# Conditioned sequence model with linear attention layers around state-space scan layers

A Trainium2 kernel in raw Bass, and a series of changes to it. Each change is traced through the code, then its result is given.

The kernel runs eight sequences of 512 tokens by 256 channels through attention layers 0 and 3 and state-space layers 1 and 2, with one hand-written instruction stream per engine. Each scan is 64 units, and each of the four compute engines interleaves its share of the units with chains named `setup`, `attention`, `before`, `tail` and `after`, all paced by the same stage tables. The tensor engine fills the PSUM banks `pb` and `att_banks`, while the scalar and vector engines read them and, with the Pool engine, which works in SBUF, produce the decays, injections, scans and gates. Order between engines comes from semaphores: `pb_full` and `pb_taken` (`pa_full` and `pa_taken` for attention) count fills and reads of each bank, and `fill_at` turns a place in `PREP_FILLS`, `TAIL_FILLS` or `POST_FILLS` into its bank and the number of fills counted before it, from which the waits are made.

## The inputs

The reference program's inputs, by name, type and shape:

~~~text
x: float32 [8, 512, 256]
cond_2048: float32 [8, 512]
itok_S_0_1023: int32 [512]
mask_BxS_ik0: int32 [8, 512]
mask_BxSx1_fk1: float32 [8, 512, 1]
L0_cond_norm_scale: float32 [256]
L0_cond_norm_bias: float32 [256]
L0_cond_Wq: float32 [256, 256]
L0_cond_bq: float32 [256]
L0_cond_Wk: float32 [256, 256]
L0_cond_bk: float32 [256]
L0_cond_Wv: float32 [256, 256]
L0_cond_bv: float32 [256]
L0_cond_film_emb_W: float32 [512, 512]
L0_cond_film_emb_b: float32 [512]
L0_cond_film_norm_scale: float32 [256]
L0_cond_film_norm_bias: float32 [256]
L0_cond_film_out_W: float32 [256, 256]
L0_cond_film_out_b: float32 [256]
L1_cond_ln_g: float32 [256]
L1_cond_ln_b: float32 [256]
L1_cond_ada_w: float32 [768, 512]
L1_cond_ada_b: float32 [768]
L1_cond_in_proj_w: float32 [1024, 256]
L1_cond_conv_w: float32 [512, 4]
L1_cond_conv_b: float32 [512]
L1_cond_x_proj_w: float32 [96, 512]
L1_cond_dt_proj_w: float32 [512, 64]
L1_cond_dt_proj_b: float32 [512]
L1_cond_A_log: float32 [512, 16]
L1_cond_D_param: float32 [512]
L1_cond_out_proj_w: float32 [256, 512]
L2_cond_W_ada: float32 [512, 768]
L2_cond_b_ada: float32 [768]
L2_cond_gamma: float32 [256]
L2_cond_beta: float32 [256]
L2_cond_W_in: float32 [256, 1024]
L2_cond_conv_w: float32 [512, 1, 4]
L2_cond_conv_b: float32 [512]
L2_cond_W_xp: float32 [512, 96]
L2_cond_W_dt: float32 [64, 512]
L2_cond_b_dt: float32 [512]
L2_cond_A_log: float32 [512, 16]
L2_cond_D_param: float32 [512]
L2_cond_W_out: float32 [512, 256]
L3_cond_ln_w: float32 [256]
L3_cond_ln_b: float32 [256]
L3_cond_Wq: float32 [256, 256]
L3_cond_bq: float32 [256]
L3_cond_Wk: float32 [256, 256]
L3_cond_bk: float32 [256]
L3_cond_Wv: float32 [256, 256]
L3_cond_bv: float32 [256]
L3_cond_W_emb: float32 [512, 512]
L3_cond_b_emb: float32 [512]
L3_cond_ln2_w: float32 [256]
L3_cond_ln2_b: float32 [256]
L3_cond_W_out: float32 [256, 256]
L3_cond_b_out: float32 [256]
~~~

## The kernel

This version passes the check below. Parts that the changes do not touch are left out, as marked.

~~~python
from contextlib import ExitStack
import concourse.bass as bass
from concourse import mybir
P = 128
B, T, D = 8, 512, 256
TT, DC = T // P, D // P
DI, CH, N = 512, 4, 16
DTR, TAPS = 64, 4
E = 512
EC = E // P
NB = 2 * N
EPS = 1e-5
MASKED = -1e30
HEADS = (16, 8)
ATT, SSM = (0, 3), (1, 2)
HALVES = 2
HC = CH // HALVES
HALF_UNITS = HC * N
UNITS = HALVES * HALF_UNITS
SCANS = 2 * B
PAIRS = B // 2
SLOTS = 4
BANK_LEAD, DECAY_LEAD, WEIGHT_LAG, SUM_LAG = 2, 2, 2, 4
BANKS, DECAYS, STATES, ROWS = 3, 4, 20, 4
INJECT_LEAD = 3
QUAD = 4
FOLDS = ((0, 1), (3, 4))
FOLD_LAG = 2
FOLDED_LAG = 12
BESIDE, SPREAD = 0, 1
KINDS = (BESIDE, SPREAD) * 7 + (SPREAD, SPREAD)
TAIL_UNITS, POST_END, PREP_END = 3, {1: 24, 2: 26}, 60
SETUP_UNITS, FIRST_PREP, FIRST_ATT = (-147, -63), (-78, -22), (-70, 32)
ATT_UNITS = ((32, 92), (93, 154), (154, 218), (218, 281))
ALU = mybir.AluOpType
ACT = mybir.ActivationFunctionType
AX = mybir.AxisListType.X
F32, BF16, I32 = mybir.dt.float32, mybir.dt.bfloat16, mybir.dt.int32
ATT_PACK = (("wq", DC * D), ("wk", DC * D), ("wv", DC * D), ("wo", DC * D),
            ("norm_g", DC), ("norm_b", DC), ("film_g", DC), ("film_b", DC), ("emb_b", 2 * DC), ("heads", P))
SSM_PACK = (("w_in", DC * 2 * DI), ("w_x", CH * (DTR + NB)), ("w_dt", DI), ("w_out", CH * D), ("conv_w", CH * TAPS),
            ("conv_b", CH), ("dt_b", CH), ("a_log", CH * N), ("d_skip", CH),
            ("norm_g", DC), ("norm_b", DC), ("ada_b", 3 * DC))
PIECES = 3
CONST_PACK = (("ident", P), ("token", TT), ("cond", EC * B), ("ones", P), ("pick", PIECES))
def columns(pack):
    at, out = 0, {}
    for name, n in pack:
        out[name] = (at, at + n)
        at += n
    return out, at
MOD_AT = {0: 0, 3: 2 * DC + TT, 1: 4 * DC + 2 * TT, 2: 6 * DC + 2 * TT}
MODS = 8 * DC + 2 * TT
GATES_AT = 64
ATT_NAMES = ("lead", "norm", "root", "xn", "turn0", "xT0", "turn1", "xT1", "k0", "kmax0", "kexp0", "k1", "kmax1",
             "kexp1", "q0", "qsub0", "qexp0", "q1", "qsub1", "qexp1", "v0", "vkeep0", "v1", "vkeep1", "kT0", "knat0",
             "kT1", "knat1", "qT0", "qcopy0", "qT1", "qcopy1", "mix", "matt", "y0", "ys0", "y1", "ys1", "ynorm",
             "yroot", "yn", "yT0", "hid0", "act0", "yT1", "hid1", "act1", "out0", "res0", "out1", "res1", "done")
PREP_NAMES = ("norm", "root", "xn", "turn", "xT", "x01", "xc01", "cv01", "th01", "u01", "x23", "xc23", "cv23", "th23",
              "u23", "xp", "dtr", "dt01", "soft", "z01", "zt01", "z23", "zt23", "last")
POST_NAMES = ("lead", "spread", "gw", "out0", "out1", "res", "gather0", "gather1", "add")
TAIL_NAMES = ("dt23", "soft", "mul")
SETUP_NAMES = ("c0", "m0", "neg", "c1", "m1", "perm", "c2", "m2", "c3", "m3", "gates", "mg")
def by_name(names, durations):
    return {kind: dict(zip(names, times, strict=True)) for kind, times in durations.items()}
ATT_STAGES = by_name(ATT_NAMES, {
    "first": (12, 8, 14, 7, 19, 9, 24, 3, 9, 0, 20, 0, 1, 2, 5, 2, 6, 1, 10, 7, 20, 10, 6, 12, 17, 2, 3, 0, 7, 0, 9,
              5, 6, 12, 0, 6, 4, 18, 13, 10, 5, 7, 2, 8, 0, 0, 0, 6, 3, 4, 4, 10),
    "second": (0, 0, 7, 0, 1, 1, 2, 0, 2, 0, 13, 2, 6, 0, 3, 0, 2, 7, 2, 9, 1, 4, 3, 1, 3, 2, 18, 6, 1, 8, 1, 2, 1, 3,
               0, 1, 7, 0, 3, 3, 3, 3, 3, 1, 0, 2, 0, 3, 0, 5, 5, 3),
    "A": (9, 0, 2, 2, 3, 0, 3, 0, 1, 3, 4, 3, 0, 6, 1, 0, 7, 0, 4, 2, 2, 8, 0, 3, 2, 1, 1, 0, 1, 4, 0, 2, 2, 0, 6, 2,
          5, 2, 3, 0, 9, 0, 2, 3, 4, 4, 0, 4, 1, 5, 2, 2),
    "B": (10, 0, 1, 12, 0, 1, 0, 3, 2, 2, 2, 5, 1, 7, 1, 0, 7, 7, 2, 2, 2, 8, 4, 1, 3, 2, 0, 2, 2, 4, 0, 1, 3, 0, 7,
          4, 4, 2, 0, 2, 3, 0, 3, 0, 1, 5, 1, 4, 0, 5, 0, 2),
    "C": (3, 2, 0, 6, 3, 3, 1, 0, 2, 0, 2, 6, 0, 5, 2, 1, 4, 7, 0, 1, 0, 8, 0, 4, 1, 2, 3, 3, 0, 3, 4, 2, 2, 1, 4, 2,
          3, 4, 2, 0, 8, 0, 4, 6, 1, 2, 4, 1, 0, 7, 2, 0),
    "D": (5, 0, 2, 3, 5, 6, 0, 0, 1, 0, 2, 4, 1, 2, 11, 2, 4, 1, 2, 2, 6, 5, 0, 4, 2, 4, 0, 1, 4, 3, 6, 4, 0, 0, 4, 1,
          5, 4, 3, 3, 4, 2, 1, 0, 3, 3, 1, 4, 0, 6, 0, 1),
    "last": (1, 1, 9, 0, 38, 0, 14, 2, 8, 3, 24, 30, 6, 4, 5, 13, 8, 10, 13, 12, 4, 12, 28, 0, 13, 26, 7, 23, 3, 2, 9,
             24, 0, 2, 2, 5, 13, 6, 8, 14, 6, 5, 0, 1, 7, 2, 1, 20, 4, 12, 11, 7),
})
PREP_STAGES = by_name(PREP_NAMES, {
    "first": (10, 0, 6, 1, 4, 4, 4, 0, 0, 4, 2, 4, 4, 14, 0, 3, 9, 6, 9, 6, 0, 7, 1, 0),
    0: (0, 0, 8, 5, 7, 1, 2, 0, 2, 8, 8, 4, 1, 0, 8, 1, 2, 2, 4, 6, 2, 10, 0, 4),
    1: (0, 6, 4, 3, 3, 8, 2, 0, 2, 4, 5, 1, 0, 3, 7, 0, 9, 5, 5, 1, 2, 13, 4, 0),
    2: (4, 4, 10, 12, 0, 5, 4, 0, 0, 1, 6, 2, 1, 2, 7, 0, 2, 2, 4, 1, 0, 5, 2, 8),
    3: (7, 2, 7, 13, 2, 2, 3, 0, 3, 1, 5, 2, 0, 5, 6, 1, 3, 1, 4, 0, 4, 4, 4, 1),
})
POST_STAGES = by_name(POST_NAMES, {
    0: (8, 4, 2, 0, 15, 2, 0, 17, 1),
    1: (0, 25, 5, 40, 15, 0, 3, 0, 6),
    2: (5, 0, 2, 10, 5, 14, 3, 13, 9),
    3: (2, 5, 0, 5, 12, 7, 14, 8, 6),
})
TAIL_STAGES = by_name(TAIL_NAMES, {
    0: (5, 33, 0),
    1: (14, 14, 11),
    2: (9, 8, 0),
    3: (8, 9, 0),
})
SETUP_STAGES = dict(zip(SETUP_NAMES, (2, 5, 0, 2, 11, 15, 1, 5, 0, 17, 0, 5), strict=True))
ALL_UNITS = SCANS * UNITS
OPENING, CLOSING = 160, 160
PREP_FILLS = (("turn0", "x0", "x2", "xp", "dt0", "z0", "z2"),
              ("turn1", "x1", "x3", "dt1", "z1", "z3"))
TAIL_FILLS = (("dt2",), ("dt3",))
POST_FILLS = (("gate", "out0", "gather0"), ("out1", "gather1"))
ATT_FILLS = ("turn0", "turn1", "k0", "k1", "q0", "q1", "v0", "v1", "kT0", "kT1", "qT0", "qT1", "mix", "y0", "y1", "yT0",
             "yT1", "out0", "out1")
ATTENTIONS = 2 * B
LONE_ATTENTIONS = (0, ATTENTIONS - 1)
def att_bank_counts():
    before, table = [0, 0, 0], {}
    for ai in range(ATTENTIONS):
# ... lines 115 to 119 left out
ATT_FILL = att_bank_counts()
def fill_at(names, what, preps, tails, posts):
    bank = 0 if what in names[0] else 1
    before = len(PREP_FILLS[bank]) * preps + len(TAIL_FILLS[bank]) * tails + len(POST_FILLS[bank]) * posts
    return bank, before + names[bank].index(what)
def kind_of(g):
    return KINDS[g % len(KINDS)]
def nth(g):
    kind = kind_of(g)
    return g // len(KINDS) * KINDS.count(kind) + KINDS[:g % len(KINDS) + 1].count(kind)
SPREAD_UNITS = [g for g in range(ALL_UNITS) if kind_of(g) == SPREAD]
def spread_unit(n):
    return SPREAD_UNITS[n - 1]
def quad_of(g):
    return g // HALF_UNITS, g % HALF_UNITS // QUAD
def fold_from(g):
    return [n for n, (source, _) in enumerate(FOLDS) if source == quad_of(g)[1]]
def fold_into(g):
    return [n for n, (_, into) in enumerate(FOLDS) if into == quad_of(g)[1]]
# ... lines 139 to 144 left out
SUMS_AT = sum_ticks()
SUM_ORDER = [g for tick in sorted(SUMS_AT) for g in SUMS_AT[tick]]
SUM_COUNT = {g: n for n, g in enumerate(SUM_ORDER, 1)}
BANK_SUMS = {}
for unit_ in SUM_ORDER:
    BANK_SUMS.setdefault((unit_ // HALF_UNITS, unit_ % HC), []).append(unit_)
GATE_TICKS = tuple(max(t for t, units in SUMS_AT.items() for k in units if k < HALF_UNITS and k % HC == c2) + 1 - HALF_UNITS
                   for c2 in range(HC))
def prep_fill(pi, what):
    return fill_at(PREP_FILLS, what, pi, pi, max(pi - 1, 0))
def tail_fill(si, what):
    return fill_at(TAIL_FILLS, what, si + 1, si, max(si - 1, 0))
def post_fill(qi, what):
    started = min(qi + 2, SCANS)
    return fill_at(POST_FILLS, what, started, started, qi)
def scan_of(si):
    return ((1, 0), (1, 1), (2, 0), (2, 1))[si % 4]
def batch_of(si):
    return si // 4 * 2 + si % 2
def ticks(stages):
    return sum(stages.values())
def att_kind(ai):
    if ai < 2:
        return ("first", "second")[ai]
    return "last" if ai == ATTENTIONS - 1 else "C" if ai == ATTENTIONS - 2 else "ABCD"[(ai - 2) % 4]
def prep_kind(pi):
    return pi % SLOTS if pi else "first"
class Walk:
# ... lines 173 to 178 left out
    def to(self, name):
        while self.now < self.start[name]:
            self.now += 1
            yield
    def over(self, ticks, count, steps):
        passed, n = 0, 0
        for n, _ in enumerate(steps, 1):
            while passed < min(ticks - 1, ticks * n // count):
                passed += 1
                self.now += 1
                yield
        assert n == count, (n, count)
class Chain:
    def __init__(self, work, ticks, start, end):
        self.work, self.ticks, self.start, self.end, self.done = work, ticks, start, end, 0
# ... lines 194 to 240 left out
def bass_cond_seq(nc, x, out, mask_cols, keep_cols, mask_rows0, mask_rows3, order, const_pack, att_packs, ssm_packs,
                  film_w, ada_w, att_rows, gate_rows):
    flat_rows = nc.dram_tensor("flat_rows", (2, NB, T), F32, kind="Internal").ap()
    mask_adds = nc.dram_tensor("mask_adds", (2, PIECES, B, T), BF16, kind="Internal").ap()
    ctx = ExitStack()
    with ctx:
        def sb(name, shape, dt=F32):
            return ctx.enter_context(nc.sbuf_tensor(name, shape, dt))
        def sem(name):
            return ctx.enter_context(nc.semaphore(name))
        def sems(name, n):
            return [sem(f"{name}{k}") for k in range(n)]
        bank = [ctx.enter_context(nc.psum_tensor(f"bank{k}", [P, 512], F32)) for k in range(8)]
# ... lines 254 to 261 left out
        def aw(layer, name):
            return att_sb[layer][:, catt[name][0]:catt[name][1]]
        def sw(layer, name):
            return ssm_sb[layer][:, cssm[name][0]:cssm[name][1]]
        def cw(name):
            return const_sb[:, cconst[name][0]:cconst[name][1]]
# ... lines 268 to 347 left out
        def past(eng, sem_, count):
            if count > 0:
                eng.wait_ge(sem_, count)
        def split(g):
            si, k = g // UNITS, g % UNITS
            half, n, c2 = k // HALF_UNITS, k % HALF_UNITS // HC, k % HC
            return si, half, n, c2, half * HC + c2
        def is_unit(g):
            return 0 <= g < ALL_UNITS
# ... lines 357 to 363 left out
        def quad_states(half, quad):
            first = (half * HALF_UNITS + quad * QUAD) % STATES
            return state[:, first:first + QUAD, :]
        def filled(eng, place):
            b, count = place
            eng.wait_ge(pb_full[b], count + 1)
            return pb[b], pb_taken[b]
        def taken(eng, place):
            b, count = place
            eng.wait_ge(pb_taken[b], count + 1)
        def dt_fills(si, h):
            return [(tail_fill if h else prep_fill)(si, f"dt{h * HC + k}") for k in range(HC)]
        def tap(layer, c, k):
            return sw(layer, "conv_w")[:, c * TAPS + k:c * TAPS + k + 1]
        def tap_count(pi, c, n):
            return (pi * CH + c // 2 * 2) * (TAPS - 2) + n * 2 + c % 2
        def att_filled(eng, ai, what):
            b, before = ATT_FILL[ai, what]
            eng.wait_ge(pa_full[b], before + 1)
            return att_banks[b], pa_taken[b]
        def att_bank(ai, what):
            b, _ = ATT_FILL[ai, what]
            return att_banks[b], pa_taken[b]
        def att_taken(eng, ai, *fills):
            for what in fills:
                b, before = ATT_FILL[ai, what]
                eng.wait_ge(pa_taken[b], before + 1)
        def before_attention(eng, ai):
            if ai > 0:
                att_taken(eng, ai - 1, "out0", "out1")
        def mod_cols(b, at, n):
            return mod_all[:, b, at:at + n]
        def rows_by_tile(b):
            return b.rearrange("(t p) d -> p t d", p=P)
        def halves(tile, h):
            return tile[:, 2 * h:2 * h + 2, :]
        def by_token(b):
            return b[:].rearrange("p (t d) -> p t d", d=D)
        block = ctx.enter_context(nc.Block())
        @block.sync
        def _(sp):
# ... lines 405 to 414 left out
            sp.wait_ge(s_ones, 2)
            sp.dma_start(right_rows[mask_pieces, :], mask_adds[0, :, 0]).then_inc(a_mask, 16)
            sp.dma_start(ssm_sb[1][:], ssm_packs[1]).then_inc(s_ssm_w[1], 16)
            sp.dma_start(x_next[1][:], rows_by_tile(x[1])).then_inc(s_x[1], 16)
# ... lines 419 to 447 left out
        def _(pool):
# ... lines 449 to 452 left out
            pool.memset(bias_rows[:], 1.0).then_inc(s_ones, 1)
            pool.memset(right_rows[:], 1.0).then_inc(s_ones, 1)
            pool.wait_ge(s_zero, 2)
            def setup():
                yield from Walk(SETUP_STAGES).to("end")
            def root(norm, var, link, done, k):
                pool.wait_ge(var, k)
                pool.tensor_tensor(norm["rstd"][:, :, 0], norm["var_eps"][:, :, 0], neg_half[:], ALU.pow).then_inc(link, 1)
                pool.wait_ge(link, k)
                pool.tensor_tensor(norm["shift"][:, :, 0], norm["minus"][:, :, 0], norm["rstd"][:, :, 0],
                                   ALU.mult).then_inc(done, 1)
            def attention(ai, layer, s, b):
# ... lines 465 to 468 left out
                yield from w.to("yroot")
                root(att_norm, a_var, a_rlink, a_rstd, 2 * ai + 2)
                yield from w.to("end")
            def step_sizes(si, s, h):
                c = slice(h * HC, (h + 1) * HC)
                for place in dt_fills(si, h):
                    taken(pool, place)
                past(pool, m_scan, si * UNITS - (HALVES - 1 - h) * HALF_UNITS)
                pool.tensor_tensor(dtu[:, c], dt[:, c], u[s][:, c], ALU.mult).then_inc(p_dtu, 1)
            def before(pi, layer, s, b):
                stages = PREP_STAGES[prep_kind(pi)]
                w = Walk(stages)
                yield from w.to("root")
                root(prep_norm, p_var, p_rlink, p_rstd, pi + 1)
                yield from w.to("z01")
                step_sizes(pi, s, 0)
                yield from w.to("end")
            def tail(si, layer, s):
                w = Walk(TAIL_STAGES[si % SLOTS])
                yield from w.to("mul")
                step_sizes(si, s, 1)
                yield from w.to("end")
            def after(qi, layer, s, b):
                yield from Walk(POST_STAGES[qi % SLOTS]).to("end")
            def inject(g):
# ... lines 494 to 498 left out
                state_free(pool, g - STATES)
                pool.tensor_tensor(state[:, g % STATES], dtu[:, c], b_rows[:, row % ROWS], ALU.mult).then_inc(m_inject[BESIDE], 1)
            def weight(g):
                si, half, n, c2, c = split(g)
# ... lines 503 to 508 left out
            def fold(half, n, source, into):
                pool.wait_ge(m_prod, half * HALF_UNITS + (into + 1) * QUAD)
                pool.dma_start(quad_states(half, into), quad_states(half, source),
                               accum_op=ALU.add).then_inc(m_fold[n], 16)
            def unit(g, part):
                if part == 0 and is_unit(g - WEIGHT_LAG):
                    weight(g - WEIGHT_LAG)
                if part == 0:
                    return
                if is_unit(g + INJECT_LEAD) and kind_of(g + INJECT_LEAD) == BESIDE:
                    inject(g + INJECT_LEAD)
                for n, (source, into) in enumerate(FOLDS):
                    done = g - FOLD_LAG + 1
                    if is_unit(g - FOLD_LAG) and done % HALF_UNITS == (into + 1) * QUAD % HALF_UNITS:
                        fold((done - 1) // HALF_UNITS, n, source, into)
            run_batches(setup, attention, before, tail, after, unit)
        @block.scalar
        def _(act):
# ... lines 527 to 536 left out
            act.wait_ge(s_const, 16)
            act.activation(silu_c[:].rearrange("p k b -> p (k b)"), cw("cond"), ACT.Silu).then_inc(s_silu, 1)
            for n in range(2):
                act.dma_start(gate_bias[:, n], gate_rows[n].partition_broadcast(B)).then_inc(s_gate_rows, 16)
# ... lines 541 to 543 left out
            def setup():
# ... lines 545 to 552 left out
                yield from w.to("end")
            def normed(norm, src, dst, root, k, done):
                act.wait_ge(root, k)
                for t in range(TT):
                    ins = act.activation(dst[:, t, :], src[:, t, :], ACT.Identity, scale=norm["rstd"][:, t, 0:1],
                                         bias=norm["shift"][:, t, 0:1])
                    if t == TT - 1:
                        ins.then_inc(done, 1)
                    yield
            def attention(ai, layer, s, b):
                stages = ATT_STAGES[att_kind(ai)]
                w = Walk(stages)
                src = x_next[s] if layer == 0 else x_res[s]
                at = ATT.index(layer)
                before_attention(act, ai)
                if layer == 0 and b >= 2:
                    for h in range(2):
                        taken(act, post_fill(2 * (b - s) - 4 + s, f"out{h}"))
                    act.dma_start(x_next[s][:], rows_by_tile(x[b])).then_inc(s_x[s], 16)
                if ai == 1:
                    act.wait_ge(s_mask_out, 16)
                if ai > 0:
                    act.dma_start(right_rows[mask_pieces, :], mask_adds[at, :, b]).then_inc(a_mask, 16)
                yield from w.to("xn")
                yield from w.over(stages["xn"], TT, normed(att_norm, src, xn, a_rstd, 2 * ai + 1, a_xn))
                for c in range(DC):
                    yield from w.to(f"xT{c}")
                    if c == 0:
                        act.wait_ge(s_att_w[layer], 16)
                    pa, done = att_filled(act, ai, f"turn{c}")
                    act.activation(xnT[:, c, :], pa[:], ACT.Identity, scale=aw(layer, "norm_g")[:, c:c + 1],
                                   bias=aw(layer, "norm_b")[:, c:c + 1]).then_inc(done, 1)
# ... lines 585 to 592 left out
                    act.wait_ge(a_krec, ai + 1)
                    act.activation(kexp[:, c, :], kexp[:, c, :], ACT.Copy, scale=krec[:, c:c + 1]).then_inc(a_kn, 1)
                for h in range(2):
                    yield from w.to(f"qexp{h}")
                    act.wait_ge(a_qsub, ai * 2 + h + 1)
                    pa, done = att_bank(ai, f"q{h}")
                    act.activation(halves(q, h), by_token(pa), ACT.Exp).then_inc(done, 1)
                keep = mod_cols(b, MOD_AT[layer] + 2 * DC, TT)
                scale, shift = mod_cols(b, MOD_AT[layer], DC), mod_cols(b, MOD_AT[layer] + DC, DC)
                if ai == 0:
                    act.wait_ge(s_keep, 1)
                for h in range(2):
                    yield from w.to(f"vkeep{h}")
                    pa, done = att_filled(act, ai, f"v{h}")
                    for t in range(2 * h, 2 * h + 2):
                        ins = act.activation(v[:, t, :], pa[:, (t % 2) * D:(t % 2 + 1) * D], ACT.Copy,
                                             scale=keep[:, t:t + 1])
                    ins.then_inc(done, 1)
                for h in range(2):
                    yield from w.to(f"knat{h}")
# ... lines 613 to 620 left out
                for c in range(DC):
                    yield from w.to(f"hid{c}")
                    if b == 0 and c == 0:
                        act.wait_ge(s_mod[layer], 1)
                    pa, done = att_filled(act, ai, f"yT{c}")
                    act.activation(xnT[:, c, :], pa[:], ACT.Silu, scale=scale[:, c:c + 1],
# ... lines 627 to 631 left out
                yield from w.to("end")
            def soft(si, layer, h):
                for k, place in enumerate(dt_fills(si, h)):
                    at = h * HC + k
                    src, done = filled(act, place)
                    act.activation(dt[:, at, :], src[:], ACT.Softplus,
                                   bias=sw(layer, "dt_b")[:, at:at + 1]).then_inc(done, 1)
            def before(pi, layer, s, b):
                stages = PREP_STAGES[prep_kind(pi)]
# ... lines 641 to 646 left out
                if b == 0:
                    act.wait_ge(s_mod[layer], 1)
                for c in range(DC):
                    bank_, done = filled(act, prep_fill(pi, f"turn{c}"))
                    act.activation(prep_xnT[s][:, c, :], bank_[:], ACT.Identity, scale=scale[:, c:c + 1],
                                   bias=shift[:, c:c + 1]).then_inc(done, 1)
                for first in (0, 2):
                    yield from w.to("xc01" if first == 0 else "xc23")
                    for c in range(first, first + 2):
                        bank_, _ = filled(act, prep_fill(pi, f"x{c}"))
                        act.activation(u[s][:, c, :], bank_[:], ACT.Identity, scale=tap(layer, c, TAPS - 1),
                                       bias=sw(layer, "conv_b")[:, c:c + 1]).then_inc(p_last_tap, 1)
                    yield from w.to("th01" if first == 0 else "th23")
                    for c in range(first, first + 2):
                        taken(act, prep_fill(pi, f"x{c}"))
                        act.activation(u[s][:, c, :], u[s][:, c, :], ACT.Silu).then_inc(p_u, 1)
                yield from w.to("dtr")
                past(act, p_flat, 16 * pi)
                bank_, done = filled(act, prep_fill(pi, "xp"))
                act.activation(x_dbl[:], bank_[0:DTR + NB, :], ACT.Copy).then_inc(done, 1)
                taken(act, prep_fill(pi, "xp"))
                past(act, m_prod, (pi - 1) * UNITS)
                act.dma_start(flat_rows[PARITY[layer, s]], x_dbl[DTR:DTR + NB, :]).then_inc(p_flat, 16)
                yield from w.to("soft")
                soft(pi, layer, 0)
                def silu_z(c):
                    bank_, done = filled(act, prep_fill(pi, f"z{c}"))
                    if c == 2:
                        act.wait_ge(pb_full[1], prep_fill(pi, "z3")[1] + 1)
                    act.activation(zh[s][:, c, :], bank_[:], ACT.Silu).then_inc(done, 1)
                yield from w.to("zt01")
                silu_z(0)
                silu_z(1)
                yield from w.to("zt23")
                silu_z(2)
                silu_z(3)
                yield from w.to("end")
            def tail(si, layer, s):
                w = Walk(TAIL_STAGES[si % SLOTS])
                yield from w.to("soft")
                soft(si, layer, 1)
                yield from w.to("end")
            def after(qi, layer, s, b):
                stages = POST_STAGES[qi % SLOTS]
                w = Walk(stages)
                if layer == 2:
                    yield from w.to("res")
                    for h in range(2):
                        bank_, done = filled(act, post_fill(qi, f"out{h}"))
                        act.activation(unsorted[s][:, h, :], bank_[:], ACT.Copy).then_inc(done, 1)
                yield from w.to("end")
            def decay_in_bank(g):
# ... lines 699 to 705 left out
                act.activation(mix_banks[g % BANKS][:], dt[:, c, :], ACT.Exp,
                               scale=neg_a[scan_of(si)[0]][:, c * N + n:c * N + n + 1]).then_inc(m_decay[BESIDE], 1)
            def b_row_in_bank(g):
                si, half, n, c2, c = split(g)
# ... lines 710 to 713 left out
            def decay_beside(g):
# ... lines 715 to 719 left out
                act.activation(decay[:, nth(g) % DECAYS, :], dt[:, c, :], ACT.Exp,
                               scale=neg_a[scan_of(si)[0]][:, c * N + n:c * N + n + 1]).then_inc(m_decay[SPREAD], 1)
            def unit(g, part):
                if part == 0:
                    if is_unit(g + BANK_LEAD):
                        (b_row_in_bank if kind_of(g + BANK_LEAD) == SPREAD else decay_in_bank)(g + BANK_LEAD)
                    return
                if is_unit(g + DECAY_LEAD) and kind_of(g + DECAY_LEAD) == SPREAD:
                    decay_beside(g + DECAY_LEAD)
            run_batches(setup, attention, before, tail, after, unit)
        @block.vector
        def _(dve):
            pro = [0]
            def setup_link(ins):
                pro[0] += 1
                ins.then_inc(s_links, 1)
                dve.wait_ge(s_links, pro[0])
# ... lines 737 to 783 left out
            def setup():
# ... lines 785 to 804 left out
                yield from w.to("end")
            def moments(norm, src, var, link):
                stats, mv = norm["stats"], norm["mv"]
                for t in range(TT):
# ... lines 809 to 813 left out
                dve.tensor_reduce(norm["var_eps"][:, :, 0], mv[:, :, 1:3], AX, ALU.add)
                dve.tensor_reduce(norm["minus"][:, :, 0], mv[:, :, 0:1], AX, ALU.max, negate=True).then_inc(var, 1)
            def chain(sem_, base, length):
                count = [0]
                def link(ins):
                    count[0] += 1
                    ins.then_inc(sem_, 1)
                    dve.wait_ge(sem_, base * length + count[0])
                return link, count
            def attention(ai, layer, s, b):
# ... lines 824 to 840 left out
                for c in range(DC):
                    yield from w.to(f"kmax{c}")
                    pa, _ = att_filled(dve, ai, f"k{c}")
                    dve.tensor_reduce(kneg[:, c:c + 1], pa[:], AX, ALU.max, negate=True).then_inc(a_kmax, 1)
                yield from w.to("q0")
                att_taken(dve, ai, "k0", "k1")
                dve.reciprocal(krec[:], ksum[:]).then_inc(a_krec, 1)
                def grouped(pa):
                    return pa[:].rearrange("p (g w) -> p g w", w=width)
# ... lines 850 to 879 left out
            def before(pi, layer, s, b):
# ... lines 881 to 886 left out
                for first in (0, 2):
                    yield from w.to("cv01" if first == 0 else "cv23")
                    for n in range(TAPS - 1):
                        k = TAPS - 2 - n
                        late = TAPS - 1 - k
                        for c in range(first, first + 2):
                            b_, _ = prep_fill(pi, f"x{c}")
                            if n == 0:
                                dve.wait_ge(p_last_tap, pi * CH + c + 1)
                            else:
                                dve.wait_ge(p_taps, tap_count(pi, c, n - 1) + 1)
# ... lines 898 to 902 left out
            def tail(si, layer, s):
                yield from Walk(TAIL_STAGES[si % SLOTS]).to("end")
            def after(qi, layer, s, b):
# ... lines 906 to 912 left out
                if layer == 1:
                    yield from w.to("res")
                    past(dve, s_out[s], 8 * (b - s))
                    for h in range(2):
                        bank_, done = filled(dve, post_fill(qi, f"out{h}"))
                        dve.tensor_tensor(halves(x_res[s], h), by_token(bank_), halves(x_next[s], h), ALU.add).then_inc(done, 2)
                    last = "out"
                else:
                    yield from w.to("add")
                    for h in range(2):
                        bank_, done = filled(dve, post_fill(qi, f"gather{h}"))
                        dve.tensor_tensor(halves(x_res[s], h), by_token(bank_), halves(x_res[s], h), ALU.add).then_inc(done, 1)
                    last = "gather"
                for h in range(2):
                    taken(dve, post_fill(qi, f"{last}{h}"))
                yield from w.to("end")
            def inject(g):
# ... lines 930 to 933 left out
                row = mix_banks[g % BANKS]
                dve.tensor_tensor(row[:], dtu[:, c, :], row[:], ALU.mult).then_inc(m_inject[SPREAD], 1)
            def scan(g):
                st, mixed = state[:, g % STATES], mix_banks[g % BANKS][:]
                dve.wait_ge(m_decay[kind_of(g)], nth(g))
                dve.wait_ge(m_inject[kind_of(g)], nth(g))
                if kind_of(g) == BESIDE:
                    ins = dve.tensor_tensor_scan(st, mixed, st, 0.0, ALU.mult, ALU.add)
                else:
                    state_free(dve, g - STATES)
                    ins = dve.tensor_tensor_scan(st, decay[:, nth(g) % DECAYS], mixed, 0.0, ALU.mult, ALU.add)
                ins.then_inc(m_scan, 1)
            def gate(si, half, c2):
                layer, s = scan_of(si)
                c = half * HC + c2
                if c == 0:
                    taken(dve, prep_fill(si, "z2"))
                    taken(dve, prep_fill(si, "z3"))
                dve.wait_ge(m_sum, SUM_COUNT[BANK_SUMS[si * HALVES + half, c2][-1]])
                taken(dve, prep_fill(si, f"z{c}"))
                dve.tensor_tensor(u[s][:, c, :], y_banks[c2][:], zh[s][:, c, :], ALU.mult).then_inc(m_gate, 1)
            def unit(g, part):
                if part == 0:
                    if is_unit(g + 1) and kind_of(g + 1) == SPREAD:
                        inject(g + 1)
                    return
                if is_unit(g):
                    scan(g)
                for c2, tick in enumerate(GATE_TICKS):
                    if g % HALF_UNITS == tick and is_unit(g - HALF_UNITS):
                        si, half, *_ = split(g - HALF_UNITS)
                        gate(si, half, c2)
            run_batches(setup, attention, before, tail, after, unit)
        @block.tensor
        def _(pe):
            pe.wait_ge(s_const, 16)
            def setup():
# ... lines 971 to 989 left out
                for layer in range(4):
                    yield from w.to(f"c{layer}")
                    pe.wait_ge(s_cond_w[layer], 16)
                    if layer == 3:
                        pe.wait_ge(s_mod[0], 1)
                    yield from w.over(SETUP_STAGES[f"c{layer}"], 2 * DC * EC, products(layer))
                yield from w.to("gates")
                pe.wait_ge(s_mod[1], 1)
                pe.wait_ge(s_mod[2], 1)
                yield from w.over(SETUP_STAGES["gates"], 2 * EC, gates())
                yield from w.to("end")
            def attention(ai, layer, s, b):
# ... lines 1002 to 1006 left out
                def free(what):
                    b_, before = ATT_FILL[ai, what]
                    past(pe, pa_taken[b_], before)
                    return att_banks[b_], pa_full[b_]
                def turn(what, src, c):
                    pa, done = free(what)
                    for t in range(TT):
                        ins = pe.transpose(pa[:, t * P:(t + 1) * P], src[:, t, c * P:(c + 1) * P], ident)
                    ins.then_inc(done, 1)
                def keys(e):
                    pa, done = free(f"k{e}")
                    for c in range(DC):
                        pe.matmul(pa[:], wt["wk"][:, c, e * P:(e + 1) * P], xnT[:, c, :], start=(c == 0), stop=False)
                        yield
                    pe.matmul(pa[:], key_bias[:, at * D + e * P:at * D + (e + 1) * P], mask_and_ones, start=False,
                              stop=True).then_inc(done, 1)
                    yield
                def per_token(what, h, lhs, weights, bias=None):
                    pa, done = free(f"{what}{h}")
                    for t in range(2 * h, 2 * h + 2):
                        dst = pa[:, (t % 2) * D:(t % 2 + 1) * D]
                        if bias is not None:
                            pe.matmul(dst, ones_rows[layer], bias, start=True, stop=False)
                        for c in range(DC):
                            ins = pe.matmul(dst, lhs[:, c, t * P:(t + 1) * P], weights[:, c, :],
                                            start=(c == 0 and bias is None), stop=(c == DC - 1))
                            if t % 2 and c == DC - 1:
                                ins.then_inc(done, 1)
                            yield
                pe_steps = 2 * DC
                for c in range(DC):
                    yield from w.to(f"turn{c}")
                    pe.wait_ge(a_xn, 2 * ai + 1)
                    turn(f"turn{c}", xn, c)
                for e in range(DC):
                    yield from w.to(f"k{e}")
                    if e == 0:
                        pe.wait_ge(s_key_bias, 1)
                        pe.wait_ge(a_mask, 16 * ai + 16)
                        att_taken(pe, ai, "turn0", "turn1")
                    yield from w.over(stages[f"k{e}"], DC + 1, keys(e))
                for what, weights, bias in (("q", wt["wq"], qv_bias[layer][:, 0:D]), ("v", wt["wv"], qv_bias[layer][:, D:2 * D])):
                    for h in range(2):
                        yield from w.to(f"{what}{h}")
                        if ai == 0:
                            pe.wait_ge(s_bias, 1)
                        yield from w.over(stages[f"{what}{h}"], pe_steps, per_token(what, h, xnT, weights, bias))
                for h in range(2):
                    yield from w.to(f"kT{h}")
                    pe.wait_ge(a_kn, ai * DC + DC)
                    pa, done = free(f"kT{h}")
                    for t in range(2 * h, 2 * h + 2):
                        for c in range(DC):
                            ins = pe.transpose(of(pa, t, c), kexp[:, c, t * P:(t + 1) * P], ident)
                    ins.then_inc(done, 1)
                for c in range(DC):
                    yield from w.to(f"qT{c}")
                    att_taken(pe, ai, "q0", "q1")
                    turn(f"qT{c}", q, c)
                yield from w.to("mix")
                att_taken(pe, ai, "v0", "v1", "kT0", "kT1")
# ... lines 1068 to 1091 left out
            def free(place):
                b_, count = place
                past(pe, pb_taken[b_], count)
                return pb[b_], pb_full[b_]
            def steps(si, layer, c, place):
                dst, done = free(place)
                w_dt = sw(layer, "w_dt")[0:DTR, :]
                pe.matmul(dst[:], w_dt[:, c * P:(c + 1) * P], x_dbl[0:DTR, :], start=True, stop=True).then_inc(done, 1)
            def before(pi, layer, s, b):
                stages = PREP_STAGES[prep_kind(pi)]
# ... lines 1102 to 1104 left out
                xn_, xnT_ = prep_xn[s], prep_xnT[s]
                def turn():
                    for c in range(DC):
                        dst, done = free(prep_fill(pi, f"turn{c}"))
                        for t in range(TT):
# ... lines 1110 to 1116 left out
                            yield
                def expand(what, first, at):
                    for e in range(first, first + 2):
                        dst, done = free(prep_fill(pi, f"{what}{e}"))
                        for c in range(DC):
                            ins = pe.matmul(dst[:], w_in[:, c, (at + e) * P:(at + e + 1) * P], xnT_[:, c, :],
                                            start=(c == 0), stop=(c == DC - 1))
                            if c == DC - 1:
                                ins.then_inc(done, 1)
                            yield
                def steps_b_c():
                    dst, done = free(prep_fill(pi, "xp"))
                    taken(pe, prep_fill(pi, "x3"))
                    pe.wait_ge(p_u, pi * CH + CH)
                    for c in range(CH):
                        ins = pe.matmul(dst[0:DTR + NB, :], w_x[:, c, :], u[s][:, c, :], start=(c == 0), stop=(c == CH - 1))
                        if c == CH - 1:
                            ins.then_inc(done, 1)
                        yield
                yield from w.to("turn")
                if pi == 0:
                    pe.wait_ge(s_ssm_w[1], 16)
                if pi == 2:
                    pe.wait_ge(s_ssm_w[2], 16)
                    pe.wait_ge(s_perm, 1)
                pe.wait_ge(p_xn, pi + 1)
                yield from w.over(stages["turn"], DC * TT, turn())
                yield from w.to("x01")
                taken(pe, prep_fill(pi, "turn1"))
                yield from w.over(stages["x01"], 2 * DC, expand("x", 0, 0))
                yield from w.to("x23")
                yield from w.over(stages["x23"], 2 * DC, expand("x", 2, 0))
                yield from w.to("xp")
                yield from w.over(stages["xp"], CH, steps_b_c())
                yield from w.to("dt01")
                taken(pe, prep_fill(pi, "xp"))
                steps(pi, layer, 1, prep_fill(pi, "dt1"))
                steps(pi, layer, 0, prep_fill(pi, "dt0"))
                yield from w.to("z01")
                yield from w.over(stages["z01"], 2 * DC, expand("z", 0, CH))
                yield from w.to("z23")
                yield from w.over(stages["z23"], 2 * DC, expand("z", 2, CH))
                yield from w.to("end")
            def tail(si, layer, s):
                w = Walk(TAIL_STAGES[si % SLOTS])
                steps(si, layer, 2, tail_fill(si, "dt2"))
                steps(si, layer, 3, tail_fill(si, "dt3"))
                yield from w.to("end")
            def after(qi, layer, s, b):
# ... lines 1166 to 1168 left out
                def per_token(what, h, lhs, weights, inc):
                    dst, done = free(post_fill(qi, f"{what}{h}"))
                    for t in range(2 * h, 2 * h + 2):
                        for c in range(CH):
                            ins = pe.matmul(dst[:, (t % 2) * D:(t % 2 + 1) * D], lhs[:, c, t * P:(t + 1) * P],
                                            weights[:, c, :], start=(c == 0), stop=(c == CH - 1))
                            if t % 2 and c == CH - 1:
                                ins.then_inc(done, inc)
                            yield
                yield from w.to("spread")
                dst, done = free(post_fill(qi, "gate"))
                pe.matmul(dst[:, 0:D], ident[on_gates, GATES_AT + b:GATES_AT + b + 1].broadcast_to([B, P]),
                          gate_nat[:, layer - 1, :], start=True, stop=True).then_inc(done, 1)
                yield from w.to("out0")
                pe.wait_ge(m_gate, qi * CH + CH)
                taken(pe, post_fill(qi, "gate"))
                yield from w.over(stages["out0"], 2 * CH, per_token("out", 0, u[s], gated_w[s], fills))
# ... lines 1186 to 1197 left out
            def skip(si, half, c2):
                layer, s = scan_of(si)
                c = half * HC + c2
                if c < HC:
                    pe.wait_ge(s_gate_nat, 2)
                    pe.wait_ge(s_mod[3], 1)
                    pe.wait_ge(s_skip, 2)
                past(pe, m_gate, si * CH + c - HC + 1)
                pe.wait_ge(p_u, si * CH + c + 1)
                pe.matmul(y_banks[c2][:], skip_diag[layer][:, c, :], u[s][:, c, :], start=True, stop=False)
            def sum_up(g):
# ... lines 1209 to 1216 left out
            def unit(g, part):
                for j in SUMS_AT.get(g, ())[part::2]:
                    sum_up(j)
            run_batches(setup, attention, before, tail, after, unit)
ATT_LINKS, PREP_LINKS = 8, 2
PARITY = {(layer, s): s for layer in SSM for s in range(2)}
def kernel(**inputs):
# ... lines 1224 to 1228 left out
    def chunks(w):
        c = w.shape[0] // P
        return w.reshape(c, P, -1).transpose(1, 0, 2).reshape(P, -1)
    def cols(vec):
        return vec.reshape(-1, P).T
    def rows_of(w):
        full = np.zeros((P, w.shape[1]), w.dtype)
        full[:w.shape[0]] = w
        return full
    def pack(parts, names):
        return np.ascontiguousarray(np.concatenate([parts[n] for n, _ in names], axis=1))
    arrays, args = {}, {}
    nc = bacc.Bacc("TRN2", target_bir_lowering=False, num_devices=1, dynamic_dma_scratch_size=4096)
    def give(name, array):
        array = np.ascontiguousarray(array)
        arrays[name] = array
        return nc.dram_tensor(name, array.shape, mb.dt.from_np(array.dtype), kind="ExternalInput").ap()
    def heads(n):
        w = np.arange(P) // (D // n)
        return (w[:, None] == w[None, :]).astype(np.float32)
# ... lines 1249 to 1288 left out
    out = nc.dram_tensor("out", (B, T, D), mb.dt.float32, kind="ExternalOutput").ap()
# ... lines 1290 to 1294 left out
~~~

## The check

Each version is built for the chip and then run in the instruction-level simulator with its race detector on. The run must end, and the outputs must be finite and agree with the reference within bounds. A version can fail by a data race (a PSUM bank conflict among them), a semaphore race, a deadlock, NaN or inf, wrong values, a read of memory that it has not written, or a refusal by the build. The simulator fills memory that was never written with NaN and refuses most reads of bytes that still belong to an earlier tile.

## Change 1, to the kernel above

~~~diff
--- before.py
+++ after.py
@@ -56,8 +56,8 @@
              "kexp1", "q0", "qsub0", "qexp0", "q1", "qsub1", "qexp1", "v0", "vkeep0", "v1", "vkeep1", "kT0", "knat0",
              "kT1", "knat1", "qT0", "qcopy0", "qT1", "qcopy1", "mix", "matt", "y0", "ys0", "y1", "ys1", "ynorm",
              "yroot", "yn", "yT0", "hid0", "act0", "yT1", "hid1", "act1", "out0", "res0", "out1", "res1", "done")
-PREP_NAMES = ("norm", "root", "xn", "turn", "xT", "x01", "xc01", "cv01", "th01", "u01", "x23", "xc23", "cv23", "th23",
-              "u23", "xp", "dtr", "dt01", "soft", "z01", "zt01", "z23", "zt23", "last")
+PREP_NAMES = ("norm", "root", "xn", "turn", "xT", "x01", "xc01", "cv01", "x23", "xc23", "cv23", "z01", "th",
+              "zt01", "xp", "dtr", "dt01", "soft", "mul", "z23", "zt23", "last")
 POST_NAMES = ("lead", "spread", "gw", "out0", "out1", "res", "gather0", "gather1", "add")
 TAIL_NAMES = ("dt23", "soft", "mul")
 SETUP_NAMES = ("c0", "m0", "neg", "c1", "m1", "perm", "c2", "m2", "c3", "m3", "gates", "mg")
@@ -80,11 +80,11 @@
              24, 0, 2, 2, 5, 13, 6, 8, 14, 6, 5, 0, 1, 7, 2, 1, 20, 4, 12, 11, 7),
 })
 PREP_STAGES = by_name(PREP_NAMES, {
-    "first": (10, 0, 6, 1, 4, 4, 4, 0, 0, 4, 2, 4, 4, 14, 0, 3, 9, 6, 9, 6, 0, 7, 1, 0),
-    0: (0, 0, 8, 5, 7, 1, 2, 0, 2, 8, 8, 4, 1, 0, 8, 1, 2, 2, 4, 6, 2, 10, 0, 4),
-    1: (0, 6, 4, 3, 3, 8, 2, 0, 2, 4, 5, 1, 0, 3, 7, 0, 9, 5, 5, 1, 2, 13, 4, 0),
-    2: (4, 4, 10, 12, 0, 5, 4, 0, 0, 1, 6, 2, 1, 2, 7, 0, 2, 2, 4, 1, 0, 5, 2, 8),
-    3: (7, 2, 7, 13, 2, 2, 3, 0, 3, 1, 5, 2, 0, 5, 6, 1, 3, 1, 4, 0, 4, 4, 4, 1),
+    "first": (10, 0, 6, 1, 4, 4, 4, 0, 0, 4, 2, 4, 4, 14, 0, 3, 9, 6, 9, 6, 0, 7),
+    0: (0, 0, 8, 5, 7, 1, 2, 0, 2, 8, 8, 4, 1, 0, 8, 1, 2, 2, 4, 6, 2, 10),
+    1: (0, 6, 4, 3, 3, 8, 2, 0, 2, 4, 5, 1, 0, 3, 7, 0, 9, 5, 5, 1, 2, 13),
+    2: (4, 4, 10, 12, 0, 5, 4, 0, 0, 1, 6, 2, 1, 2, 7, 0, 2, 2, 4, 1, 0, 5),
+    3: (7, 2, 7, 13, 2, 2, 3, 0, 3, 1, 5, 2, 0, 5, 6, 1, 3, 1, 4, 0, 4, 4),
 })
 POST_STAGES = by_name(POST_NAMES, {
     0: (8, 4, 2, 0, 15, 2, 0, 17, 1),
@@ -101,8 +101,8 @@
 SETUP_STAGES = dict(zip(SETUP_NAMES, (2, 5, 0, 2, 11, 15, 1, 5, 0, 17, 0, 5), strict=True))
 ALL_UNITS = SCANS * UNITS
 OPENING, CLOSING = 160, 160
-PREP_FILLS = (("turn0", "x0", "x2", "xp", "dt0", "z0", "z2"),
-              ("turn1", "x1", "x3", "dt1", "z1", "z3"))
+PREP_FILLS = (("turn0", "x0", "x2", "z0", "xp", "dt0", "z2"),
+              ("turn1", "x1", "x3", "z1", "dt1", "z3"))
 TAIL_FILLS = (("dt2",), ("dt3",))
 POST_FILLS = (("gate", "out0", "gather0"), ("out1", "gather1"))
 ATT_FILLS = ("turn0", "turn1", "k0", "k1", "q0", "q1", "v0", "v1", "kT0", "kT1", "qT0", "qT1", "mix", "y0", "y1", "yT0",
@@ -480,7 +480,7 @@
                 w = Walk(stages)
                 yield from w.to("root")
                 root(prep_norm, p_var, p_rlink, p_rstd, pi + 1)
-                yield from w.to("z01")
+                yield from w.to("mul")
                 step_sizes(pi, s, 0)
                 yield from w.to("end")
             def tail(si, layer, s):
@@ -656,10 +656,18 @@
                         bank_, _ = filled(act, prep_fill(pi, f"x{c}"))
                         act.activation(u[s][:, c, :], bank_[:], ACT.Identity, scale=tap(layer, c, TAPS - 1),
                                        bias=sw(layer, "conv_b")[:, c:c + 1]).then_inc(p_last_tap, 1)
-                    yield from w.to("th01" if first == 0 else "th23")
-                    for c in range(first, first + 2):
-                        taken(act, prep_fill(pi, f"x{c}"))
-                        act.activation(u[s][:, c, :], u[s][:, c, :], ACT.Silu).then_inc(p_u, 1)
+                yield from w.to("th")
+                for c in range(CH):
+                    taken(act, prep_fill(pi, f"x{c}"))
+                    act.activation(u[s][:, c, :], u[s][:, c, :], ACT.Silu).then_inc(p_u, 1)
+                def silu_z(c):
+                    bank_, done = filled(act, prep_fill(pi, f"z{c}"))
+                    if c == 2:
+                        act.wait_ge(pb_full[1], prep_fill(pi, "z3")[1] + 1)
+                    act.activation(zh[s][:, c, :], bank_[:], ACT.Silu).then_inc(done, 1)
+                yield from w.to("zt01")
+                silu_z(0)
+                silu_z(1)
                 yield from w.to("dtr")
                 past(act, p_flat, 16 * pi)
                 bank_, done = filled(act, prep_fill(pi, "xp"))
@@ -669,14 +677,6 @@
                 act.dma_start(flat_rows[PARITY[layer, s]], x_dbl[DTR:DTR + NB, :]).then_inc(p_flat, 16)
                 yield from w.to("soft")
                 soft(pi, layer, 0)
-                def silu_z(c):
-                    bank_, done = filled(act, prep_fill(pi, f"z{c}"))
-                    if c == 2:
-                        act.wait_ge(pb_full[1], prep_fill(pi, "z3")[1] + 1)
-                    act.activation(zh[s][:, c, :], bank_[:], ACT.Silu).then_inc(done, 1)
-                yield from w.to("zt01")
-                silu_z(0)
-                silu_z(1)
                 yield from w.to("zt23")
                 silu_z(2)
                 silu_z(3)
@@ -1146,14 +1146,14 @@
                 yield from w.over(stages["x01"], 2 * DC, expand("x", 0, 0))
                 yield from w.to("x23")
                 yield from w.over(stages["x23"], 2 * DC, expand("x", 2, 0))
+                yield from w.to("z01")
+                yield from w.over(stages["z01"], 2 * DC, expand("z", 0, CH))
                 yield from w.to("xp")
                 yield from w.over(stages["xp"], CH, steps_b_c())
                 yield from w.to("dt01")
                 taken(pe, prep_fill(pi, "xp"))
                 steps(pi, layer, 1, prep_fill(pi, "dt1"))
                 steps(pi, layer, 0, prep_fill(pi, "dt0"))
-                yield from w.to("z01")
-                yield from w.over(stages["z01"], 2 * DC, expand("z", 0, CH))
                 yield from w.to("z23")
                 yield from w.over(stages["z23"], 2 * DC, expand("z", 2, CH))
                 yield from w.to("end")
~~~

The change moves the z0 and z1 products and their Silu ahead of `xp`, gathers the four Silu passes over `u[s]` into one stage, and reorders `PREP_FILLS` and the stage names to match. Two things are to be checked: whether the tensor engine fills `pb` in the order that `PREP_FILLS` counts, and whether no engine waits on `pb_taken` or `pb_full` for work queued behind its own wait.

The tensor engine's `before` now issues the turns, `expand("x", 0, 0)`, `expand("x", 2, 0)`, `expand("z", 0, CH)`, `steps_b_c()`, dt1, dt0 and `expand("z", 2, CH)`. Bank 0 receives turn0, x0, x2, z0, xp, dt0, z2, and bank 1 receives turn1, x1, x3, z1, dt1, z3. `PREP_FILLS` lists these seven and six places in that order, so each count from `fill_at` names the right fill.

In the first prep, `free` asks three takes for z0 and z1, and four for xp and dt1. The fourth takes come from `silu_z(0)` and `silu_z(1)`, which wait only for z0 and z1. xp also needs `p_u` from the four Silus of `th`, queued before `zt01`. dt0 needs xp's copy at `dtr`, and z2 and z3 need `soft`. Pool's `step_sizes` waits for both dt reads at `mul`, one to six ticks after `soft` starts in every table. In `PREP_NAMES` the stage that answers each of these waits precedes the stage that waits, so no stream blocks its own answer.

Verdict: it passes the check.

Result: the version passed the check.

## Change 2, on top of change 1

~~~diff
--- before.py
+++ after.py
@@ -1154,6 +1154,8 @@
                 taken(pe, prep_fill(pi, "xp"))
                 steps(pi, layer, 1, prep_fill(pi, "dt1"))
                 steps(pi, layer, 0, prep_fill(pi, "dt0"))
+                yield from w.to("z01")
+                yield from w.over(stages["z01"], 2 * DC, expand("z", 0, CH))
                 yield from w.to("z23")
                 yield from w.over(stages["z23"], 2 * DC, expand("z", 2, CH))
                 yield from w.to("end")
~~~

The change issues `expand("z", 0, CH)` a second time in the tensor engine's `before`, after the `dt1` and `dt0` products, and keeps the earlier call. Two things are to be checked: whether every increment of `pb_full` matches exactly one place counted in `PREP_FILLS`, and whether `free` holds each write to `pb` until `dt0` and `dt1` have been read from those banks.

Each call of `expand("z", 0, CH)` increments `pb_full[0]` and `pb_full[1]` once. `PREP_FILLS` counts seven places for bank 0 and six for bank 1, but the tensor engine now makes eight and seven fills. In the first prep bank 0 counts turn0 1, x0 2, x2 3, z0 4, xp 5, dt0 6. The repeated z0 adds 7, the count that belongs to z2.

`free(prep_fill(pi, "z0"))` asks for `pb_taken[0]` of 3 on both calls. The engine has already waited for 5 in `taken(pe, prep_fill(pi, "xp"))`, so the second call holds nothing back. The `soft` read of dt0 in `pb[0]` starts once `pb_full[0]` is 6, which dt0's own product supplies. The repeated z0 matmuls come next on the tensor engine and write that same bank, with no wait for dt0's take.

The Trainium skill's PSUM page says that such a write and a ScalarE read on one bank and quadrant collide. dt0 is read before z2, so this race is met before the miscount.

Verdict: it fails with a data race.

Result: the version failed with a data race.

~~~text
PsumBankConflict: PSUM bank conflict (core 0): Activation READ(bank6) and the earlier PE WRITE(bank6) both use PSUM bank 6, partitions 0-31, and nothing orders them: the earlier instruction is PE instruction #213 and engine Activation is only synchronized with PE instructions through #210. Two engines may not access one 2048-byte PSUM bank within the same 32-partition quadrant at the same time, reads included and whether or not their bytes overlap (here partitions 0-127 on PE and 0-127 on Activation): the bank is one single-ported RAM per partition and the hardware does not arbitrate. On trn2 the NEFF runs to completion and NRT reports TRAINIUM_NC_ERROR_TYPE_PSUM_COLLISION (NRT_EXEC_COMPLETED_WITH_ERR, code 1004), a colliding read can return corrupted data and a colliding Activation or DVE write is mostly dropped; measured for every pairing of a PE write, an Activation read or write and a DVE read or write in one block, clean across quadrants and across banks. Order the two with a semaphore wait, or put them on different banks. (neuron-cc's scheduler fences such pairs, in a pass concourse does not run; Tile serializes the accesses to each PSUM bank.)
[cut]
~~~

## Change 3, to the kernel above

~~~diff
--- before.py
+++ after.py
@@ -28,9 +28,9 @@
 FOLD_LAG = 2
 FOLDED_LAG = 12
 BESIDE, SPREAD = 0, 1
-KINDS = (BESIDE, SPREAD) * 7 + (SPREAD, SPREAD)
+KINDS = ((BESIDE, SPREAD) * 3 + (SPREAD, SPREAD)) * 2
 TAIL_UNITS, POST_END, PREP_END = 3, {1: 24, 2: 26}, 60
-SETUP_UNITS, FIRST_PREP, FIRST_ATT = (-147, -63), (-78, -22), (-70, 32)
+SETUP_UNITS, FIRST_PREP, FIRST_ATT = (-139, -68), (-81, -18), (-70, 34)
 ATT_UNITS = ((32, 92), (93, 154), (154, 218), (218, 281))
 ALU = mybir.AluOpType
 ACT = mybir.ActivationFunctionType
@@ -64,41 +64,41 @@
 def by_name(names, durations):
     return {kind: dict(zip(names, times, strict=True)) for kind, times in durations.items()}
 ATT_STAGES = by_name(ATT_NAMES, {
-    "first": (12, 8, 14, 7, 19, 9, 24, 3, 9, 0, 20, 0, 1, 2, 5, 2, 6, 1, 10, 7, 20, 10, 6, 12, 17, 2, 3, 0, 7, 0, 9,
-              5, 6, 12, 0, 6, 4, 18, 13, 10, 5, 7, 2, 8, 0, 0, 0, 6, 3, 4, 4, 10),
-    "second": (0, 0, 7, 0, 1, 1, 2, 0, 2, 0, 13, 2, 6, 0, 3, 0, 2, 7, 2, 9, 1, 4, 3, 1, 3, 2, 18, 6, 1, 8, 1, 2, 1, 3,
-               0, 1, 7, 0, 3, 3, 3, 3, 3, 1, 0, 2, 0, 3, 0, 5, 5, 3),
-    "A": (9, 0, 2, 2, 3, 0, 3, 0, 1, 3, 4, 3, 0, 6, 1, 0, 7, 0, 4, 2, 2, 8, 0, 3, 2, 1, 1, 0, 1, 4, 0, 2, 2, 0, 6, 2,
-          5, 2, 3, 0, 9, 0, 2, 3, 4, 4, 0, 4, 1, 5, 2, 2),
-    "B": (10, 0, 1, 12, 0, 1, 0, 3, 2, 2, 2, 5, 1, 7, 1, 0, 7, 7, 2, 2, 2, 8, 4, 1, 3, 2, 0, 2, 2, 4, 0, 1, 3, 0, 7,
-          4, 4, 2, 0, 2, 3, 0, 3, 0, 1, 5, 1, 4, 0, 5, 0, 2),
-    "C": (3, 2, 0, 6, 3, 3, 1, 0, 2, 0, 2, 6, 0, 5, 2, 1, 4, 7, 0, 1, 0, 8, 0, 4, 1, 2, 3, 3, 0, 3, 4, 2, 2, 1, 4, 2,
-          3, 4, 2, 0, 8, 0, 4, 6, 1, 2, 4, 1, 0, 7, 2, 0),
-    "D": (5, 0, 2, 3, 5, 6, 0, 0, 1, 0, 2, 4, 1, 2, 11, 2, 4, 1, 2, 2, 6, 5, 0, 4, 2, 4, 0, 1, 4, 3, 6, 4, 0, 0, 4, 1,
-          5, 4, 3, 3, 4, 2, 1, 0, 3, 3, 1, 4, 0, 6, 0, 1),
-    "last": (1, 1, 9, 0, 38, 0, 14, 2, 8, 3, 24, 30, 6, 4, 5, 13, 8, 10, 13, 12, 4, 12, 28, 0, 13, 26, 7, 23, 3, 2, 9,
-             24, 0, 2, 2, 5, 13, 6, 8, 14, 6, 5, 0, 1, 7, 2, 1, 20, 4, 12, 11, 7),
+    "first": (24, 15, 12, 14, 10, 33, 0, 28, 37, 17, 0, 19, 32, 25, 0, 0, 7, 5, 46, 22, 55, 40, 2, 6, 21, 32, 27, 32,
+              23, 2, 30, 34, 27, 45, 40, 14, 64, 56, 69, 9, 13, 26, 31, 4, 0, 15, 65, 3, 3, 4, 36, 1),
+    "second": (1, 1, 0, 0, 1, 3, 6, 4, 1, 2, 4, 6, 3, 11, 0, 6, 6, 0, 4, 5, 5, 2, 9, 27, 5, 4, 6, 2, 1, 2, 0, 3, 1, 2,
+               1, 5, 0, 1, 1, 1, 5, 2, 1, 0, 0, 0, 3, 8, 2, 9, 0, 0),
+    "A": (7, 1, 1, 0, 1, 1, 0, 3, 3, 4, 6, 1, 0, 7, 3, 1, 4, 0, 4, 3, 2, 4, 3, 12, 3, 2, 0, 0, 1, 1, 0, 7, 0, 4, 0, 1,
+          2, 2, 1, 1, 4, 5, 1, 0, 1, 3, 1, 0, 5, 0, 3, 7),
+    "B": (9, 0, 2, 1, 4, 3, 3, 2, 3, 2, 6, 1, 3, 2, 2, 10, 3, 0, 8, 11, 0, 4, 1, 1, 5, 2, 1, 0, 2, 2, 0, 8, 3, 0, 2,
+          0, 4, 2, 1, 2, 0, 5, 3, 2, 6, 1, 3, 0, 1, 6, 0, 2),
+    "C": (3, 1, 1, 6, 5, 4, 0, 3, 0, 0, 7, 0, 0, 2, 4, 0, 5, 5, 0, 2, 2, 3, 6, 5, 0, 3, 0, 4, 5, 6, 0, 5, 2, 2, 1, 0,
+          2, 2, 3, 0, 3, 6, 5, 5, 8, 1, 5, 0, 3, 2, 1, 0),
+    "D": (3, 3, 0, 5, 5, 1, 2, 0, 4, 0, 4, 1, 0, 7, 2, 0, 5, 1, 1, 4, 1, 7, 5, 5, 9, 6, 1, 2, 1, 0, 2, 2, 1, 3, 1, 4,
+          0, 1, 3, 0, 7, 2, 1, 0, 1, 7, 4, 0, 4, 0, 2, 0),
+    "last": (27, 7, 5, 13, 41, 23, 19, 35, 0, 85, 3, 17, 83, 0, 14, 101, 1, 37, 10, 31, 66, 20, 0, 9, 40, 18, 43, 12,
+             2, 13, 29, 2, 50, 8, 3, 10, 12, 21, 82, 12, 10, 22, 78, 0, 41, 4, 10, 28, 35, 6, 0, 7),
 })
 PREP_STAGES = by_name(PREP_NAMES, {
-    "first": (10, 0, 6, 1, 4, 4, 4, 0, 0, 4, 2, 4, 4, 14, 0, 3, 9, 6, 9, 6, 0, 7, 1, 0),
-    0: (0, 0, 8, 5, 7, 1, 2, 0, 2, 8, 8, 4, 1, 0, 8, 1, 2, 2, 4, 6, 2, 10, 0, 4),
-    1: (0, 6, 4, 3, 3, 8, 2, 0, 2, 4, 5, 1, 0, 3, 7, 0, 9, 5, 5, 1, 2, 13, 4, 0),
-    2: (4, 4, 10, 12, 0, 5, 4, 0, 0, 1, 6, 2, 1, 2, 7, 0, 2, 2, 4, 1, 0, 5, 2, 8),
-    3: (7, 2, 7, 13, 2, 2, 3, 0, 3, 1, 5, 2, 0, 5, 6, 1, 3, 1, 4, 0, 4, 4, 4, 1),
+    "first": (4, 3, 0, 23, 6, 11, 19, 7, 0, 4, 15, 5, 2, 23, 2, 12, 6, 15, 6, 0, 5, 6, 20, 3),
+    0: (1, 2, 5, 6, 5, 4, 2, 1, 3, 0, 7, 6, 3, 5, 1, 0, 2, 2, 2, 7, 2, 12, 3, 2),
+    1: (0, 1, 9, 6, 6, 2, 3, 1, 0, 0, 11, 2, 2, 8, 2, 0, 3, 4, 7, 5, 6, 12, 2, 0),
+    2: (5, 0, 15, 11, 0, 3, 5, 2, 1, 1, 1, 5, 3, 1, 10, 4, 2, 3, 1, 0, 6, 1, 10, 1),
+    3: (7, 3, 6, 12, 5, 0, 3, 2, 3, 1, 4, 1, 3, 5, 0, 1, 2, 4, 4, 0, 8, 1, 1, 4),
 })
 POST_STAGES = by_name(POST_NAMES, {
-    0: (8, 4, 2, 0, 15, 2, 0, 17, 1),
-    1: (0, 25, 5, 40, 15, 0, 3, 0, 6),
-    2: (5, 0, 2, 10, 5, 14, 3, 13, 9),
-    3: (2, 5, 0, 5, 12, 7, 14, 8, 6),
+    0: (8, 21, 36, 29, 67, 5, 32, 0, 51),
+    1: (8, 41, 28, 34, 88, 4, 3, 22, 30),
+    2: (2, 13, 23, 26, 29, 12, 13, 72, 42),
+    3: (7, 0, 2, 21, 2, 14, 30, 31, 5),
 })
 TAIL_STAGES = by_name(TAIL_NAMES, {
-    0: (5, 33, 0),
-    1: (14, 14, 11),
-    2: (9, 8, 0),
-    3: (8, 9, 0),
+    0: (18, 81, 25),
+    1: (11, 34, 8),
+    2: (38, 6, 5),
+    3: (30, 3, 8),
 })
-SETUP_STAGES = dict(zip(SETUP_NAMES, (2, 5, 0, 2, 11, 15, 1, 5, 0, 17, 0, 5), strict=True))
+SETUP_STAGES = dict(zip(SETUP_NAMES, (42, 6, 13, 9, 12, 65, 19, 20, 0, 20, 11, 44), strict=True))
 ALL_UNITS = SCANS * UNITS
 OPENING, CLOSING = 160, 160
 PREP_FILLS = (("turn0", "x0", "x2", "xp", "dt0", "z0", "z2"),
@@ -569,10 +569,11 @@
                     for h in range(2):
                         taken(act, post_fill(2 * (b - s) - 4 + s, f"out{h}"))
                     act.dma_start(x_next[s][:], rows_by_tile(x[b])).then_inc(s_x[s], 16)
-                if ai == 1:
+                if ai == 0:
+                    act.wait_ge(s_bias, 1)
                     act.wait_ge(s_mask_out, 16)
-                if ai > 0:
-                    act.dma_start(right_rows[mask_pieces, :], mask_adds[at, :, b]).then_inc(a_mask, 16)
+                act.dma_start(right_rows[mask_pieces, :],
+                              mask_adds[at, :, b]).then_inc(a_mask, 16)
                 yield from w.to("xn")
                 yield from w.over(stages["xn"], TT, normed(att_norm, src, xn, a_rstd, 2 * ai + 1, a_xn))
                 for c in range(DC):
@@ -599,8 +600,8 @@
                     act.activation(halves(q, h), by_token(pa), ACT.Exp).then_inc(done, 1)
                 keep = mod_cols(b, MOD_AT[layer] + 2 * DC, TT)
                 scale, shift = mod_cols(b, MOD_AT[layer], DC), mod_cols(b, MOD_AT[layer] + DC, DC)
-                if ai == 0:
-                    act.wait_ge(s_keep, 1)
+                if b == 0:
+                    act.wait_ge(s_mod[layer], 1)
                 for h in range(2):
                     yield from w.to(f"vkeep{h}")
                     pa, done = att_filled(act, ai, f"v{h}")
~~~

The change sets new `KINDS` and stage times, has the scalar engine load `right_rows` for every attention, the first included, and replaces its `s_keep` wait with `s_mod[layer]`. Two things are to be checked: whether `a_mask` reaches `16 * ai + 16` only once that attention's sole load of `right_rows` has landed, and whether `s_mod[layer]` covers the `keep` columns that `vkeep` reads.

`sp.dma_start(right_rows[mask_pieces, :], mask_adds[0, :, 0]).then_inc(a_mask, 16)` still stands in the sync engine's stream behind `sp.wait_ge(s_ones, 2)`. For `ai == 0` the scalar engine now loads the same `PIECES = 3` rows of `right_rows`, behind `s_bias` and `s_mask_out`. Both loads raise `a_mask`, and none of these three waits is on it. The Trainium skill's DMA page says that only a completion semaphore orders two DMAs, so the two writes of `right_rows` race.

By the same page a three-partition load uses three engines, and its sequencer adds the other 13 at once. With both loads in flight `a_mask` can stand at 26 before any row lands, past the 16 that the keys want. Once both finish it is 32, attention 1's count, before that attention's own load. That second fault comes later, behind `before_attention`.

`keep` is the `TT` = 4 columns from `MOD_AT[layer] + 2 * DC`. `vkeep` reads them behind the new load in the scalar stream, so the `s_mod[layer]` wait does not order the two loads.

Verdict: it fails with a data race.

Result: the version failed with a data race.

~~~text
RaceCondition: Single-core race (core 0)
WRITE(right_rows) without proper synchronization with prior op WRITE(right_rows) that updates a_mask_row to 16, but this WRITE only waited on a_mask_row >= 0. Both are SDMA packets (numbered per (queue, engine) ring, over the whole run, in the order their producers registered them): prior is packets on HWDGE queue of Activation (qActDynamicHW) engines 0,1,2 (#16 on engine 0); current is packets on HWDGE queue of SP (qSPDynamicHW) engines 0,1,2 (#7 on engine 0): different DMA queues, and nothing but a waited semaphore orders packets across queues. Remedy: wait the earlier DMA's semaphore before [cut]
[cut]
~~~
